# A change to a kernel

A Trainium2 kernel in raw Bass. Each change is traced through the code before it is run; then its result is given, and at the end why.

## The kernel

This version passes the check below. Parts that the changes do not touch are left out, as marked.

~~~python
from contextlib import ExitStack
import concourse.bass as bass
from concourse import mybir
P = 128
D = 64
TPC = 8
CE = P * TPC
U = 8
LEAD = 4
# ... lines 10 to 16 stand in the diff
NEG = -1.0e30
BIG = 1.0e30
TOP = 96
SB = 256
TG = 30
GE = P * TG
KF = 5
PC = 7
JP = TG // 2
ROUND = 12582912.0
F32 = mybir.dt.float32
I32 = mybir.dt.int32
I16 = mybir.dt.int16
BF16 = mybir.dt.bfloat16
ALU = mybir.AluOpType
ACT = mybir.ActivationFunctionType
AX = mybir.AxisListType.X
class Step:
    def __init__(self, sem):
        self.sem, self.before = sem, 0
    def at(self, g):
        return self.before + g + 1
def gnn_kernel(nc, a, out):
    N, E = a["x"].shape[0], a["src"].shape[0]
    def loop(eng, start, end):
        return nc.Fori(start, end, engines=bass.OrderedEngineSet([eng.engine]), hint_back_edge=True)
    C = -(-E // CE)
    NG = -(-(N + P) // (2 * P * GT)) * 2
    NT = NG * GT
    NPAD = NT * P
    FULL, TAIL = N // P, N % P
    HALF = C // 2
    TWICE = C * CE - E
    assert C % 2 == 0 and PE_TURNS % HOTS == 0 and C * KEPT % TPC == 0 and HALF <= P and TWICE % TPC == 0 and TAIL and E >= CE and (C - 1) * CE < E
    DUP = TWICE // TPC
    NGR = -(-E // GE)
    NSB = -(-N // SB)
    TWICE_G = NGR * GE - E
    assert NGR % 2 and NSB % 2 and NSB // 2 == 24 and E >= GE
    with ExitStack() as ctx:
        def sb(name, shape, dt=F32):
            return ctx.enter_context(nc.sbuf_tensor(name, shape, dt))
        def sem(name):
            return ctx.enter_context(nc.semaphore(name))
        def dram(name, shape, dt=F32):
            return nc.dram_tensor(name, shape, dt, kind="Internal").ap()
        msg_src = dram("msg_src", (NPAD, D))
        msg_dst = dram("msg_dst", (NPAD, D))
        att = dram("att", (NPAD, 3 * (D + 1)), BF16)
        dst_kept = dram("dst_kept", (P, C * TPC))
        DT = -(-C * TPC // P)
        dst_rows = dram("dst_rows", (DT * P // TPC, CE), I16)
        src_kept = dram("src_kept", (P, C * TPC), I32)
        sage_rows = dram("sage_rows", (NPAD, 3 * D), BF16)
        rec_b = dram("rec_b", (NGR, P, KF * TG), BF16)
        iota_kept = dram("iota_kept", (1, JP * (NSB + P) * 2), BF16)
        rec_f = dram("rec_f", (NGR, P, TG))
        srow = dram("srow", (NGR, NSB * P), BF16)
        dcol = dram("dcol", (NGR, P, NSB))
        pair_rows = dram("pair_rows", (NSB, 2, NGR * P), BF16)
        bcol = dram("bcol", (P, NGR * NSB))
        soft = dram("soft", (NPAD, D + 2))
        QUADS = C * KEPT // TPC
        kept_rows = dram("kept_rows", (C, P, KEPT * D))
        soft_dst = dram("soft_dst", (NPAD, 1))
        X = sb("X", [P, NT, D])
        acc = sb("acc", [P, NPAD])
        keep = sb("keep", [P, NT * D])
        base_bc = sb("base_bc", [P, C])
        base0 = sb("base0", [P, C])
        base_i = sb("base_i", [1, C], I32)
        node_of = sb("node_of", [P, C])
        rounds_i = sb("rounds_i", [1, 1], I32)
        ident = sb("ident", [P, P])
        iota_f = sb("iota_f", [P, P])
        lower = sb("lower", [P, P])
        trash = sb("trash", [P, 1])
        small = sb("small", [P, 32])
        gbase = sb("gbase", [P, NGR])
        gbase0 = sb("gbase0", [P, NGR])
# ... lines 97 to 257 left out
        def phase(name, take, plan, rows, early=None, counting=None):
            with ExitStack() as scratch:
# ... lines 260 to 493 left out
                def groups(eng, plan):
                    def iteration(i, k, hi):
                        for lag, f in plan:
                            s = k - lag
                            if s < hi and not (isinstance(i, int) and i * 2 + s < 0):
                                f(eng, i * 2 + s, s % 2, i + (s // 2 + 1))
                    for k in range(6):
                        iteration(k // 2, k % 2, 2)
                    with loop(eng, 3, NG // 2) as i:
                        for k in range(2):
                            iteration(i, k, 2)
                    for k in range(2, 2 + max(lag for lag, _ in plan)):
                        iteration(NG // 2 - 1, k, 2)
# ... lines 507 to 536 left out
                        counting(pool)
                if take in ("prop", "sage1", "sage2"):
                    @block.gpsimd
                    def _(pool):
                        for g in range(NG):
                            nodes = slice(g * (GT * P), (g + 1) * (GT * P))
                            if take != "prop":
                                after(pool, "sums", g)
                            done(pool.memset(acc[0:TOP, nodes], 0.0), "zeroed")
                            if take == "sage2":
                                done(pool.memset(acc[TOP:TOP + 1, nodes], NEG), "no_max")
            for k in range(len(rows)):
                outs[k] += 16 * (NG // 2)
            for n in used:
                steps[n].before += NG
        ones = [0]
        s_acc0 = sem("acc_zeroed")
        gathered = [sem(f"gathered{k}") for k in range(U)]
        stored = [sem(f"kept_stored{k}") for k in range(KRING)]
        s_const, n_const = sem("constant_columns"), [0]
        s_next = sem("next_bases")
        n_next = [0]
        def zero_records():
            half = REC0 + 3300
            with nc.Block() as block:
                @block.vector
                def _(dve):
                    dve.memset(acc[:, REC0:half], 0.0).then_inc(s_acc0, 1)
                @block.gpsimd
                def _(pool):
                    pool.memset(acc[:, half:REC1], 0.0).then_inc(s_acc0, 1)
                    pool.memset(acc[:, DST0:DST1], 0.0).then_inc(s_acc0, 1)
        def move_bases(dve, to_start):
            if to_start:
                dve.tensor_copy(base_bc[:], base0[:]).then_inc(s_next, 1)
            else:
                dve.tensor_scalar(base_bc[:], base_bc[:], float(P), float(N), ALU.add, ALU.min).then_inc(s_next, 1)
            dve.drain()
            dve.tensor_copy(base_i[:], base_bc[0:1, :]).then_inc(s_next, 1)
            dve.tensor_scalar(node_of[:], base_bc[:], iota_p1[:, 0:1], -1.0, ALU.add, ALU.add).then_inc(s_next, 1)
            dve.drain()
        def edge_pass(name, stages, src_table, cols, bufs, programs, rows_user, oh_user="sums", win_user="pre",
                      last_stage="acc", win_table=None, wcols=0, wroom=0, edges=False, by_row=None, pe_turns=U, oht=F32, kept=0, paces=()):
            with ExitStack() as scope:
                S = {n: scope.enter_context(nc.semaphore(f"{name}_{n}")) for n in stages.split()}
                loaded = [scope.enter_context(nc.semaphore(f"{name}_loaded{k}")) for k in range(2)]
                row_in = [scope.enter_context(nc.semaphore(f"{name}_row{k}")) for k in range(2 if by_row is not None else 0)]
                kept_in = [scope.enter_context(nc.semaphore(f"{name}_kept{h}")) for h in range(U if kept else 0)]
                FETCHED = TPC - kept
                def buf(n, shape, dt=F32, k=2):
                    return [scope.enter_context(nc.sbuf_tensor(f"{name}_{n}{i}", shape, dt)) for i in range(k)]
                B = {"G": buf("G", [P, TPC, cols], k=U), "idx": buf("idx", [P, TPC], I32, k=U),
                     "OH": buf("OH", [P, TPC, P], k=HOTS), "drel": buf("drel", [P, TPC])}
                if win_table is not None:
                    B["win"], B["OHT"] = buf("win", [P, wcols + wroom]), buf("OHT", [P, TPC, P], oht)
                if edges:
                    B["edge"] = buf("edge", [P, TPC, D])
                if by_row is not None:
                    B["row"] = buf("row", [P, CE], I16)
                for n, shape, dt, k in bufs:
                    B[n] = buf(n, shape, dt, k)
                load_inc = 16 * ((win_table is not None) + edges)
                with nc.Block() as block:
                    @block.vector
                    def _(dve):
                        if "msg" in B:
                            for m in B["msg"]:
                                dve.memset(m[:, :, D:D + 1], 1.0).then_inc(s_const, 1)
                            n_const[0] += len(B["msg"])
                            dve.wait_ge(s_const, n_const[0])
                        move_bases(dve, True)
                rounds = nc.values_load(rounds_i[0:1, 0:1], min_val=1, max_val=NT)
                with nc.Fori(0, rounds) as r:
                    def at(c, back=0):
                        return c + (1 + U - back)
                    def chunks(eng, *stages, per=U):
                        def iteration(i, k, hi):
                            for lag, body in stages:
                                s = k - lag
                                if s < hi and not (isinstance(i, int) and i * per + s < 0):
# ... lines 617 to 623 stand in the diff
                        for k in range(C % per + max(lag for lag, _ in stages)):
                            iteration(C // per, k, C % per)
                    def wait_gather(eng, h, turn):
                        if kept:
                            eng.wait_ge(kept_in[h], turn * 16)
                        eng.wait_ge(gathered[h], turn * (16 * FETCHED))
                    def wait_loads(eng, h, turn, per=U):
                        eng.wait_ge(loaded[h % 2], turn * (per // 2 * load_inc) + (h // 2 + 1 - per // 2) * load_inc)
                    def wait_row(eng, h, turn):
                        eng.wait_ge(row_in[h % 2], turn * (U // 2 * 16) + (h // 2 + 1 - U // 2) * 16)
                    K = dict(wait_row=wait_row, S=S, B=B, at=at, rows_user=rows_user, oh_user=oh_user, wait_gather=wait_gather, wait_loads=wait_loads, chunks=chunks)
                    def run(eng, key, per=U):
                        chunks(eng, *[(lag, lambda c, h, turn, last, f=f: f(K, eng, c, h, turn)) for lag, f in programs[key]], per=per)
                    def gather(eng, c, h, turn):
                        eng.wait_ge(S[rows_user], at(c, U))
                        eng.wait_ge(S["idx"], at(c))
                        hold(eng)
                        for j in range(FETCHED):
                            if j % 2 == 0 and paces[j // 2]:
                                user, back = paces[j // 2]
                                if not (isinstance(c, int) and at(c, back) <= 0):
                                    eng.wait_ge(S[user], at(c, back))
                                    hold(eng)
                            gather_tile(eng, h, j)
                    def gather_tile(eng, h, j):
                        eng.indirect_dma_start(B["G"][h][:, j, :], None, src_table, bass.IndirectOffsetOnAxis(
                            ap=B["idx"][h][:, j:j + 1], axis=0)).then_inc(gathered[h], 16)
                    with nc.Block() as block:
                        if load_inc:
                            @block.sync
                            def _(sp):
                                def body(c, h, turn, last):
                                    b = h % 2
                                    if win_table is not None:
                                        first = sp.value_load(base_i[0:1, bass.ds(c, 1)], min_val=0, max_val=N)
                                        sp.wait_ge(S[win_user], at(c, 2))
                                        hold(sp)
                                        with nc.allow_non_contiguous_dma("a window's column"):
                                            sp.dma_start(B["win"][b][:, 0:wcols], win_table[bass.ds(first, P), 0:wcols]).then_inc(loaded[b], 16)
                                    if edges:
                                        sp.wait_ge(S["edge_turned"], at(c, 2))
                                        hold(sp)
                                        lo = E - CE if last else c * CE
                                        rows = a["edge_attr_64"][bass.ds(lo, CE), :].rearrange("(p j) d -> p j d", j=TPC)
                                        sp.dma_start(B["edge"][b][:], rows).then_inc(loaded[b], 16)
                                def load_row(c, h, turn, last):
                                    b = h % 2
                                    sp.wait_ge(S["oht"], at(c, 2))
                                    hold(sp)
                                    with nc.allow_non_contiguous_dma("a row for every partition"):
                                        sp.dma_start(B["row"][b][:], dst_rows[bass.ds(c, 1), :].broadcast_to([P, CE])).then_inc(row_in[b], 16)
                                def load_kept(c, h, turn, last):
                                    sp.wait_ge(S[rows_user], at(c, U))
                                    hold(sp)
                                    sp.dma_start(B["G"][h][:, FETCHED:TPC, :].rearrange("p j d -> p (j d)"), kept_rows[bass.ds(c, 1)].rearrange("o p n -> p (o n)")).then_inc(kept_in[h], 16)
                                chunks(sp, *([(0, load_kept)] if kept else []), (2, body), *([(by_row, load_row)] if by_row is not None else []))
                        @block.gpsimd
                        def _(eng):
                            chunks(eng, (0, lambda c, h, turn, last: gather(eng, c, h, turn)))
                        @block.vector
                        def _(dve):
                            for s in S.values():
                                dve.sem_inc(s, U)
                            run(dve, "dve")
                            dve.wait_ge(S[last_stage], at(C - 1))
                            move_bases(dve, False)
                        @block.scalar
                        def _(act):
                            run(act, "act")
                        @block.tensor
                        def _(pe):
                            run(pe, "pe", pe_turns)
                    with nc.Block() as block:
                        @block.gpsimd
                        def _(eng):
                            landed = [(C // U + (k < C % U)) * (16 * FETCHED) for k in range(U)]
                            for s, n in zip(gathered, landed):
                                eng.wait_ge(s, n)
                            eng.inc_swdge_sem(gathered, landed, mode="sub")
                        @block.sync
# ... lines 704 to 718 left out
        def copy_indices(K, act, c, h, turn):
            S, B, at = K["S"], K["B"], K["at"]
            act.wait_ge(S[K["rows_user"]], at(c, U))
# ... lines 722 to 770 left out
        def msg_pe_prep(K, pe, c, h, turn):
            S, B, at, b = K["S"], K["B"], K["at"], h % 2
            K["wait_loads"](pe, h, turn, PE_TURNS)
# ... lines 774 to 806 left out
        def store_kept(pool, q):
            pool.wait_ge(gathered[q % KRING], (q // KRING + 1) * (16 * TPC))
            per = TPC // KEPT
            pool.dma_start(kept_rows[q * per:(q + 1) * per].rearrange("c p n -> p c n"), kept_G[q % KRING].rearrange("p (c j) d -> p c (j d)", j=KEPT)).then_inc(stored[q % KRING], 16)
# ... lines 811 to 1825 left out
        edge_pass("msg", "drel oh idx oht edge_turned edgeT wp_hi wp_rest wp_mid wp_lo pre summed msg sums acc", msg_src, D,
# ... lines 1827 to 1830 left out
                  rows_user="summed", win_user="wp_rest", win_table=msg_dst, wcols=D, edges=True, by_row=2, pe_turns=PE_TURNS, oht=BF16, kept=KEPT,
                  paces=(("sums", U), ("edge_turned", U - 3), ("pre", U - 2)))
# ... lines 1833 to 1886 left out
        edge_pass("soft", "drel oh idx oht pen scores top u peak hi rest mid lo joined peaks apart top_row less ratio rows spread e1 e2 e3 e4 ex msg scaled by part sums acc",
# ... lines 1888 to 1893 left out
                  rows_user="msg", win_user="peaks", win_table=soft_dst, wcols=1, wroom=1, by_row=0, oht=BF16, paces=(None, ("spread", U - 2), ("scores", U - 3), ("sums", U - 1)))
# ... lines 1895 to 1918 left out
~~~

## The check

Each version is built for the chip and then run in the instruction-level simulator with its race detector on. The run must end, and the outputs must be finite and agree with the reference within bounds. A version can fail by a data race, a semaphore race, a deadlock, NaN or inf, wrong values, a read of memory that it has not written, or a refusal by the build. The simulator fills memory that was never written with NaN and refuses most reads of bytes that still belong to an earlier tile. The race detector takes semaphore waits and drains, with what follows from them, as order. Queue order serves between TensorE's matmuls and transposes, except in the row-tile case below; on another engine it does not order a compute instruction's write after an earlier compute instruction's read, whatever the distance. It also counts as data races, when nothing orders them, two engines on one PSUM bank and 32-partition quadrant, reads included; two matmuls from different row tiles of one tiling mode into one bank and quadrant; and two Pool instructions in which different Q7 cores both read or both write the same 16 partitions, the cores being counted from each operand's start partition. A wait on an engine's compute instruction covers its earlier compute instructions. Most reads of SBUF or PSUM bytes last written under another tensor's name are refused, padding included.

## Change 1, to the kernel above

~~~diff
--- before.py
+++ after.py
@@ -10,7 +10,7 @@
 HOTS = 4
 KEPT = 2
 KRING = 6
-PE_TURNS = 4
+PE_TURNS = 28
 EARLY = (2, 3)
 GT = 10
 XG = 42
@@ -617,7 +617,7 @@
                                     body((i * per) + s, s % per, i + (s // per + 1), isinstance(i, int) and i * per + s == C - 1)
                         unrolled = -(-max(lag for lag, _ in stages) // per) or 1
                         for k in range(unrolled * per):
-                            iteration(k // per, k % per, U)
+                            iteration(k // per, k % per, per)
                         with loop(eng, unrolled, C // per) as i:
                             for k in range(per):
                                 iteration(i, k, per)
~~~

### Trace

1. Hunk 1 sets `PE_TURNS` from 4 to 28. In the printed code it reaches the assertion `PE_TURNS % HOTS == 0`, `pe_turns=PE_TURNS` of the `msg` pass, and `msg_pe_prep`'s `K["wait_loads"](pe, h, turn, PE_TURNS)`. Hunk 2 changes the limit in `chunks`' prologue from `U` to `per`. No buffer, bank, shape or semaphore is added.

2. Build assertions: 28 % 4 = 0, so `PE_TURNS % HOTS == 0` holds. The others do not contain the constant.

3. Who sees hunk 2? SP and Pool call `chunks` without `per`, and `run(dve, "dve")` and `run(act, "act")` use `per=U`. The `soft` pass keeps the default `pe_turns=U`. For all of these `per` is 8, so the limit is the same number. Only the TensorE stream of the `msg` pass changes.

4. Does the prologue still cover every chunk? With `per` = 28 and largest lag L up to 28, `unrolled` is 1 and k runs 0..27. A stage gets s = k - lag, which is at most 27, so `s < hi` is always true with `hi` = 28. Negative s is stopped by `isinstance(i, int) and i * per + s < 0`. With the old limit of 8, a stage at s = 8..27 would have been skipped, and the semaphores it increments would have stayed behind. Hunk 2 is what prevents that.

5. The middle and the end need C, but E is not printed. N is between 12289 and 12544, from `NSB // 2 == 24` and the odd count. C is a multiple of 4, from `C * KEPT % TPC == 0`. Taking C = 196 as a trial (E = 200000 satisfies the printed divisibility conditions): the loop is `loop(eng, 1, 7)`. At i = 1, k = 0, a lag of 2 gives s = -2, c = 26, h = 26, turn = 1 + (-1 + 1) = 1. At i = 6, k = 27, lag 0 gives c = 195. The tail has C % 28 = 0 and runs L rows of `iteration(7, k, 0)`: only s < 0 passes, so lag 2 gets c = 194 and 195.

6. Another C, for example 200: C // 28 = 7 and C % 28 = 4. The tail admits s < 4, hence c = 196..199, and lagged stages follow. The formula holds for both of these values; a C below 28 would make the prologue run past the end. Nothing printed suggests so small an edge count for more than 12000 nodes, though E itself is not visible.

7. Does the order of TensorE work change? In every version, virtual row k calls the stages in list order for chunk k - lag. The prologue, loop and tail merely cut that one sequence at other places. `at(c)` depends on c alone, so every stage wait and increment keeps its value and its place. No new cross-engine cycle can come from that.

8. The loads wait is the one value that depends on `per`: `turn * (per // 2 * load_inc) + (h // 2 + 1 - per // 2) * load_inc`, with `load_inc` = 32 for window plus edge. Chunk 0: 448 + (1 - 14) * 32 = 32, the first pair of DMAs on slot 0. Chunk 27: 448 + (13 + 1 - 14) * 32 = 448, which is 14 loads of slot 1. Chunk 28: turn 2, h 0, 896 - 416 = 480, the 15th load of slot 0. Chunk 195: turn 7, h 27, 3136 = 98 * 32. In each case the count is c // 2 + 1 loads, so the wait asks for the whole of its own load and no more.

9. Can h up to 27 select a wrong slot? Parity is kept, since 28 is even: `b = h % 2` equals c % 2. The four one-hot buffers repeat with 28 % 4 = 0, so h % HOTS equals c % 4. An 8-deep slot chosen by h would go wrong, but under 4 turns h ran only 0..3, so h could not already serve as an 8-deep index. A bare `[h]` into a four-entry ring would be an index error; most TensorE stage bodies stand in left-out lines, so this stays a remaining risk. The printed `msg_pe_prep` reduces h.

10. Register arithmetic: c = i * 28 + s and turn * 448 use factors that are not powers of two. `turn * (16 * FETCHED)` with `FETCHED` = 6 is a factor of 96 in the same kind of wait, so such products are already formed. The negative constant -416 is always outweighed, since turn is at least 1.

11. The loop body becomes seven times longer. The Trainium skill's advanced-details page gives TensorE a 128KB instruction cache with 16KB lines; running beyond it is a fetch cost, not a matter of order.

12. Forecast: the two hunks belong together, and the same sequence with the same semaphore values comes out. The riskiest access is TensorE's read of an edge slot, closed by the `wait_loads` count of step 8. What remains open is a bare ring index in unseen lines. A pass is expected.

Verdict before the run: it passes the check (chance of passing: 89 in 100).

### Result

The version passed the check. It also gave the right result on a Trainium2 chip.

## Why change 1 passed

A near version deadlocked:

~~~text
DeadlockException: Deadlock detected!
simulate(): machine quiescent with 5 timeline(s) still parked — deadlock:
  The program has branches, so an instruction said to be still to come may never run.
  Core 0: ACT is stuck at I-5943 (EventSemaphore, just before kernel.py:766): msg_edge_turned (Sem188) is 16 and must be >= 17. DVE I-4861 (EventSemaphore) adds 8 on each pass of its loop, and DVE is stuck in that loop at I-5351; 41 more instructions would add to it.
[cut]
~~~

From that version to this one:

~~~diff
--- before.py
+++ after.py
@@ -618,5 +618,5 @@
                         unrolled = -(-max(lag for lag, _ in stages) // per) or 1
                         for k in range(unrolled * per):
-                            iteration(k // per, k % per, U)
+                            iteration(k // per, k % per, per)
                         with loop(eng, unrolled, C // per) as i:
                             for k in range(per):
~~~

The place most easily broken is the prologue of `chunks` in the `msg` TensorE stream. With `per` = 28 and no lag above 28 it runs k = 0..27 once, and `iteration` calls a stage only if `s < hi`. `iteration(k // per, k % per, per)` makes that limit 28, so no stage is dropped; the loop and tail then carry on.

The near version has the same 28 turns but passes `U`, which is 8. Every stage at s = 8..27 is skipped in the prologue. The semaphores start at 8 through `dve.sem_inc(s, U)`, the 8 that the message attributes to DVE, and `at(c)` is c + 9. Eight chunks, 0..7, therefore give 16, and chunk 8 needs 17: the message's `msg_edge_turned (Sem188) is 16 and must be >= 17`. TensorE is the likely missing incrementer, as its stage bodies are left out.

With 4 turns the same `U` did no harm, because s in the prologue was at most 3. The rule comes from the code: a limit not below the turns per trip drops no stage, whatever its lag.

`wait_loads` also holds with the longer trip: chunk 28 asks for 896 - 416 = 480 = 15 × 32, its own load of slot 0.

The trace in hindsight. The forecast was right. Step 4 decided it: it named s = 8..27 as what a limit of 8 would skip, and the near version stopped at exactly chunk 8. Step 8's values 32, 448, 480 and 3136 recount correctly.



Step 9 left open a bare `[h]` into a four-entry ring, in lines left out; the pass settles that no such index breaks this version. Steps 5 and 6 rested on trial values of C, since E is not printed. The pass does not reveal C, but it leaves no sign of one below 28. Step 10's register products raised no build refusal.

To carry over. When one engine's trips are unrolled by a different count than the others', compare every limit in the shared prologue and tail with that engine's own count: a limit written for the common count, where it is below the engine's own turns per trip, can silently drop stages, and their semaphores stop there.
